# A change to a kernel

A Trainium2 kernel in raw Bass. Each change is traced through the code before it is run; then its result is given, and at the end why.

## The inputs

From the reference program:

~~~python
kernel_name = 'mk_perceiver_d2_seqx_r8_e969d4'
~~~

The reference program's inputs, by name, type and shape:

~~~text
x: float32 [16, 64, 256]
ctx_512: float32 [16, 128, 64]
L0_xattn_Wq: float32 [2048, 256]
L0_xattn_w_kc_q: float32 [16, 128, 192]
L0_xattn_w_kc_kv: float32 [16, 128, 64]
L0_xattn_W_qr: float32 [16, 192, 64]
L0_xattn_W_kr: float32 [16, 64, 64]
L0_xattn_Wo: float32 [256, 2048]
L0_attn_Wq: float32 [256, 256]
L0_attn_Wk: float32 [256, 256]
L0_attn_Wv: float32 [256, 256]
L0_attn_Wo: float32 [256, 256]
L0_ffn_SU_ug: float32 [256]
L0_ffn_SU_dp: float32 [1024]
L0_ffn_Wscale_ug: float32 [2048]
L0_ffn_Wscale_dp: float32 [256]
L0_ffn_W_up: float32 [1024, 256]
L0_ffn_W_gate: float32 [1024, 256]
L0_ffn_W_down: float32 [256, 1024]
L1_xattn_Wq: float32 [256, 256]
L1_xattn_Wkv_expand: float32 [512, 64]
L1_xattn_Wout: float32 [256, 256]
L1_attn_W_qkv: float32 [8192, 256]
L1_attn_W_z: float32 [4096, 256]
L1_attn_W_a: float32 [32, 256]
L1_attn_W_b: float32 [32, 256]
L1_attn_conv_w: float32 [8192, 4]
L1_attn_A_log: float32 [32]
L1_attn_dt_bias: float32 [32]
L1_attn_norm_w: float32 [128]
L1_attn_W_out: float32 [256, 4096]
L1_ffn_gate_w: float32 [32, 256]
L1_ffn_Wg: float32 [32, 96, 256]
L1_ffn_Wu: float32 [32, 96, 256]
L1_ffn_Wd: float32 [32, 256, 96]
~~~

## The kernel

This version passes the check below. Parts that the changes do not touch are left out, as marked.

~~~python
import numpy as np
import concourse.bass as bass
from concourse import mybir
from contextlib import ExitStack
F32 = mybir.dt.float32
ALU = mybir.AluOpType
ACT = mybir.ActivationFunctionType
AX = mybir.AxisListType
P = 128
B, S, D = 16, 64, 256
TILES = B * S // P
DC = D // P
# ... lines 13 to 19 left out
HK, HV, DK = 16, 32, 128
# ... lines 21 to 98 left out
        PS = root.enter_context(nc.psum_tensor("PS", [P, 8, 512], F32))
# ... lines 100 to 122 left out
def phase1(nc, d, sb, semaphores, C, over, X, HT, PS, con, carrier, bn, mv, ve, rstd, hn, kvr, kvT, ctT, TTd, W2, weights, early, b1, q):
# ... lines 124 to 126 left out
    with ExitStack() as ctx:
# ... lines 128 to 151 left out
        with nc.Block() as block:
# ... lines 153 to 299 left out
            def _(a):
                def keep_hT(t):
                    a.wait_ge(s["turned"], t + 1)
                    a.activation(HT[:, :, t * P:(t + 1) * P], PS[:, TILE_BANK[t], 0:D].rearrange("p (c n) -> p c n", c=DC),
                                 ACT.Copy).then_inc(s["hT"], 1)
                def folded(h):
                    u, p = h // 2, h % 2
                    a.wait_ge(s["cf"], h + 1)
                    a.activation(cw[:, u % 2, :, :].rearrange("p k (t r n) -> p k t r n", t=3, r=2)[:, :, :, p, :],
                                 PS[:, 0, 0:DC * CQ].rearrange("p (k t n) -> p k t n", k=DC, t=3), ACT.Copy).then_inc(s["cs"], 1)
                    if p == 1:
                        a.wait_ge(s["wf"], u + 1)
                        a.activation(mw[:, u % 2, :, :], PS[:, 1, 0:3 * DCTX].rearrange("p (t n) -> p t n", t=3), ACT.Copy).then_inc(s["ms"], 1)
                        a.activation(W2[:, u, :], PS[:, 1, D:2 * D], ACT.Copy).then_inc(s["ws"], 1)
# ... lines 314 to 321 left out
                def keep_keys(u, f):
# ... lines 323 to 325 left out
                    a.activation(tts[:, f, :].rearrange("p (b r s) -> p r b s", b=4, r=2),
                                 PS[:, qbank(f, 0):qbank(f, 0) + 2, 0:256].rearrange("p r (b s) -> p r b s", b=4), ACT.Copy).then_inc(s[f"ts{f}"], 1)
# ... lines 328 to 437 left out
def phase2(nc, d, sb, semaphores, C, over, each, X, HT, PS, carrier, bn, mv, ve, rstd, hn, kvr, kvT, ctT, TTd, W2, weights, early, yA, acc, th, b1, q):
# ... lines 439 to 441 left out
    with ExitStack() as ctx:
# ... lines 443 to 478 left out
        wk, wv, wz, wc, wo, nw, wab, al, dtb = early
        with nc.Block() as block:
# ... lines 481 to 492 left out
            def _(pe):
# ... lines 494 to 546 left out
                def project(t, a):
# ... lines 548 to 569 left out
                def scores(t, a):
                    p, n = at(t)
                    pe.wait_ge(s[f"kb{p}"], n * 2 + a + 1)
                    pe.wait_ge(s[f"vv{p}"], (n * 2 + a) * 4 + 4)
                    for c in range(DC):
                        for b in range(2):
                            for r in range(2):
                                rows = slice(64 * r, 64 * r + 64)
                                mm = pe.matmul(PS[64 * b:64 * b + S, 2 * p + r, c * 256:(c + 1) * 256], qT[rows, p, c, b * S:(b + 1) * S],
                                               keys(p)[rows, 2 * c + b, :, :].rearrange("p h s -> p (h s)"), start=True, stop=True)
                    mm.then_inc(s[f"sc{p}"], 1)
# ... lines 581 to 596 left out
                def project_out(t, a):
                    p, n = at(t)
                    wo = aw[:, :, 3 * D:4 * D] if a == 0 else xw[:, :, D:2 * D]
                    pe.wait_ge(s[f"ot{p}"], n * 2 + a + 1)
                    for k in range(DC):
                        mm = pe.matmul(PS[:, 2 * p + 1, 0:D], oT[:, p, k, :], wo[:, k, :], start=(k == 0), stop=(k == DC - 1))
                    mm.then_inc(s[f"out{p}"], 1)
# ... lines 604 to 677 left out
            def _(a):
# ... lines 679 to 687 left out
                def keep_x(t, b):
                    p, n = at(t)
                    a.wait_ge(s[f"tp{p}"], n * 4 + b + 1)
                    a.activation(b1[:, p, b * 1024:(b + 1) * 1024], both(p), ACT.Copy).then_inc(s[f"pt{p}"], 1)
                def keep_context(t):
                    p, n = at(t)
                    for b in range(2):
                        a.wait_ge(s[f"cx{p}"], n * 2 + b + 1)
                        a.activation(ctxT(p)[:, :, b * S:(b + 1) * S], bank(p, b).rearrange("p (g s) -> p g s", s=S),
                                     ACT.Copy).then_inc(s[f"ct{p}"], 1)
                def keep_hT(t, q):
# ... lines 699 to 705 left out
                    elif q == 3:
                        a.activation(HT[:, :, t * P:(t + 1) * P], chunks(x[:, 0:D]), ACT.Copy).then_inc(s[f"hT{p}"], 1)
                    else:
                        a.activation(hT[:, p, :, :], chunks(x[:, 0:D]), ACT.Copy).then_inc(s[f"hT{p}"], 1)
                def keep_qv(t, k):
                    p, n = at(t)
                    a.wait_ge(s[f"qk{p}"], n * 2 + k + 1)
                    a.activation(qT[:, p, :, :], chunks(bank(p, 0)[:, 0:D]), ACT.Copy).then_inc(s[f"q{p}"], 1)
                    a.wait_ge(s[f"vm{p}"], n * 2 + k + 1)
                    for b in range(2):
                        for h in range(2):
                            a.activation(vb[64 * h:64 * h + S, p, b * PAIRS:(b + 1) * PAIRS, h, :],
                                         PS[64 * b:64 * b + S, 2 * p + 1, 0:D].rearrange("p (g h d) -> p g h d", h=2, d=HD)[:, :, h, :],
                                         ACT.Copy).then_inc(s[f"vv{p}"], 1)
# ... lines 720 to 723 left out
                def keep_p(t, k):
                    p, n = at(t)
                    a.wait_ge(s[f"tp{p}"], n * 4 + k + 3)
                    a.activation(b2[:, p, 1024:2048], both(p), ACT.Copy).then_inc(s[f"pt{p}"], 1)
                def keep_o(t, k):
                    p, n = at(t)
                    a.wait_ge(s[f"av{p}"], n * 2 + k + 1)
                    a.activation(oT[:, p, :, :], chunks(bank(p, 0)[:, 0:D]), ACT.Copy).then_inc(s[f"ot{p}"], 1)
                def w_tap(k):
# ... lines 733 to 735 left out
                    a.activation(acc[:, k % 2, :], PS[:, k % 2, :], ACT.Copy, scale=wc[:, 0, 4 * k + 3:4 * k + 4]).then_inc(s["w_tap"], 1)
# ... lines 737 to 739 left out
                def keep_hadamard(t):
                    p, n = at(t)
                    a.wait_ge(s[f"fh{p}"], n + 1)
                    a.activation(qT[:, p, :, :], chunks(bank(p, 1)[:, 0:D]), ACT.Copy, scale=D ** -0.5).then_inc(s[f"fhs{p}"], 1)
                def tanh(t, b):
                    p, n = at(t)
                    a.wait_ge(s[f"ug{p}"], n * 2 + b + 1)
                    a.activation(b2[:, p, b * 512:(b + 1) * 512], bank(p, 1), ACT.Tanh, scale=0.5).then_inc(s[f"th{p}"], 1)
# ... lines 748 to 801 left out
            def _(v):
# ... lines 803 to 817 left out
                def residual(t, q):
                    p, n = at(t)
                    v.wait_ge(s[f"out{p}"], n * 4 + q + 1)
                    v.tensor_tensor(X[:, t, :], X[:, t, :], bank(p, q % 2)[:, 0:D], ALU.add).then_inc(s[f"res{p}"], 1)
# ... lines 822 to 892 left out
                sums_x(5, 0); mask_spread(3, 1); spread_x(5, 1); residual(2, 3); stats(2, 3); sums_x(5, 1); apply(2, 3)
                sums(3, 1); residual(4, 0); stats(4, 0); spread_x(6, 0); apply(4, 0); sums_x(6, 0); spread_x(6, 1)
                residual(3, 3); stats(3, 3); sums_x(6, 1); apply(3, 3); residual(5, 0); stats(5, 0); key_blocks(4, 0)
                apply(5, 0); spread_x(7, 0); mask_spread(4, 0); sums_x(7, 0); spread_x(7, 1); sums(4, 0); key_blocks(5, 0)
                sums_x(7, 1); residual(6, 0); stats(6, 0); mask_spread(5, 0); apply(6, 0); residual(4, 1); stats(4, 1)
                apply(4, 1); sums(5, 0); key_blocks(6, 0); residual(7, 0); stats(7, 0); mask_spread(6, 0); apply(7, 0)
                sums(6, 0); glu(4, 0); residual(5, 1); stats(5, 1); apply(5, 1); key_blocks(7, 0); glu(4, 1)
                mask_spread(7, 0); residual(6, 1); stats(6, 1); residual(4, 2); apply(6, 1); stats(4, 2); sums(7, 0)
                apply(4, 2); glu(5, 0); glu(6, 0); residual(7, 1); stats(7, 1); key_blocks(4, 1); apply(7, 1); glu(6, 1)
                mask_spread(4, 1); glu(5, 1); sums(4, 1); residual(6, 2); stats(6, 2); apply(6, 2); glu(7, 0); residual(5, 2)
                stats(5, 2); apply(5, 2); glu(7, 1); key_blocks(6, 1); key_blocks(5, 1); residual(7, 2); stats(7, 2)
                mask_spread(5, 1); apply(7, 2); residual(4, 3); mask_spread(6, 1); stats(4, 3); sums(5, 1)
                key_blocks(7, 1); apply(4, 3); sums(6, 1); mask_spread(7, 1); residual(5, 3); stats(5, 3); sums(7, 1)
                w_conv(0); residual(6, 3); w_conv(1); stats(6, 3); w_silu(0); apply(5, 3); apply(6, 3); residual(7, 3)
                w_silu(1); stats(7, 3); w_conv(2); apply(7, 3); w_silu(2)
def phase3(nc, d, sb, semaphores, C, over, each, X, HT, PS, carrier, early, yA, acc, th, bn, mv, ve, rstd, hn, wg0):
    TK = B * S
    with ExitStack() as ctx:
        ga = sb(ctx, "ga", [P, TILES, 2 * HV])
        wk, wv, wz, wc, wo, nw, wab, al, dtb = early
# ... lines 913 to 930 left out
        ogT = sb(ctx, "ogT", [P, 2, TK])
        z2 = sb(ctx, "z2", [P, TILES, 2, DK])
# ... lines 933 to 943 left out
        T = sb(ctx, "T", [P, 2, TILES, S])
# ... lines 945 to 951 left out
        s = semaphores(ctx, "ab_mm ab_v ab_a ab_p ab_b ab_g ab_r win vin zin cin oin nin nws pj tap conv th y zz zt z2 u16 qq kk dg nr nm rr gj gm dps e ed et av pd "
                            "d1 sin sub d3 t16 x xs yy tu mt zs ct mss o us ms gz fz og0 og1 ogt ogs wo xa todd wof vt vc zero sx gin nst nrt nap", "p3_")
# ... lines 954 to 959 left out
        LAST = HK - 1
# ... lines 961 to 969 left out
        def wide(b0):
            return PS[:, b0:b0 + 2, :].rearrange("p k n -> p (k n)")
        def bank(k):
            return PS[:, k, :].rearrange("p (n s) -> p n s", s=S)
# ... lines 974 to 980 stand in the diff
            return ZB[m] if j < LAST else (1, 0, 1, 0)[m]
        def wbank(m):
# ... lines 983 to 991 left out
        with nc.Block() as block:
            @block.sync
            def _(sp):
# ... lines 995 to 1002 left out
                def load_out(h):
                    o = KW + VW + ZW
                    sp.dma_start(wo[:, :, :].rearrange("p c n -> p (c n)"), head(h)[:, o:o + 2 * D]).then_inc(s["oin"], 16)
# ... lines 1006 to 1042 left out
                def step(j):
                    h = j + 1
                    if h + 1 < HK:
                        sp.wait_ge(s["conv"], h * 24)
                        load_taps(h + 1)
                        sp.wait_ge(s["pj"], h * NQ + 4)
                        load_kq(h + 1)
                    if h < HK:
                        blocks_out(h)
# ... lines 1052 to 1064 stand in the diff
                for name in ("pj", "tap", "th", "y"):
                    sp.sem_inc(s[name], AHEAD)
                sp.sem_inc(s["conv"], 3 * AHEAD)
# ... lines 1068 to 1074 left out
                for j in range(HK):
# ... lines 1076 to 1078 left out
            def _(pe):
                def project(h, q):
# ... lines 1081 to 1085 left out
                    if h == 0:
                        pe.wait_ge(s["conv"], 3 * PLACE[q] - 3)
                    elif q == 7:
                        pe.wait_ge(s["conv"], h * 24 + 21)
                    elif q >= 2:
                        pe.wait_ge(s["conv"], h * 24 + q * 3 - 3)
                    elif h == 1:
                        pe.wait_ge(s["conv"], (21, 24)[q])
                    elif h == 2:
                        pe.wait_ge(s["conv"], (48, 42)[q])
                    elif h > 2:
                        pe.wait_ge(s["z2"], h * 4 + q - 5)
# ... lines 1098 to 1103 left out
                def project_z(j, m):
# ... lines 1105 to 1110 left out
                    elif j == 0:
                        pe.wait_ge(s["z2"], (1, 3)[m - 2])
                    elif j == LAST:
                        pe.wait_ge(s["z2"], j * 4 + max(0, m - 1))
                    elif m == 1 or m == 3:
                        pe.wait_ge(s["z2"], j * 4 + (m + 1) // 2)
                    else:
                        pe.wait_ge(s["conv"], j * 24 + (42 if m == 0 else 48))
# ... lines 1119 to 1124 left out
                def decay_sums(h):
                    for hv in range(2):
                        pe.wait_ge(s["gm"], h * 2 + hv + 1)
                        if hv == 0 and h == 1:
                            pe.wait_ge(s["e"], 2)
                            pe.wait_ge(s["z2"], 2)
                        elif hv == 0 and h == 2:
                            pe.wait_ge(s["gz"], 1)
                        elif hv == 0 and h > 2:
                            pe.wait_ge(s["xa"], h * 2 - 4)
                        pe.matmul(PS[:, 6 + hv, :], C("after"), flat(gm[:, hv, :, :]), start=True, stop=True).then_inc(s["dps"], 1)
                def scores(h):
                    pe.wait_ge(s["y"], h * NQ + (4 if h > 0 else 5))
                    if h > 0:
                        pe.wait_ge(s["dg"], h * 2)
                    if h > 1:
                        pe.wait_ge(s["ogs"], h * 2 - 2)
# ... lines 1142 to 1155 left out
                def turn_v(h, hv):
                    pe.wait_ge(s["y"], h * NQ + 6 + 2 * hv)
                    if hv == 1:
                        pe.wait_ge(s["vc"], h * 2 + 1)
                    elif h < 2:
                        pe.wait_ge(s["av"], h * 2 + 2)
                        pe.wait_ge(s["pd"], h * 2 + 2)
                    else:
                        pe.wait_ge(s["xa"], h * 2 - 3)
                    for n in range(TILES):
                        mm = pe.transpose(PS[:, 2 + n // 4, (n % 4) * P:(n % 4 + 1) * P], y(2 + hv, 3 + hv, n * P, P)[:, 0, :], C("ident"))
                    mm.then_inc(s["vt"], 1)
                def place(hv, b):
                    return 64 * b if hv == 0 else 64 * (1 - b)
                def cross(j):
                    pe.wait_ge(s["t16"], j * 64 + 64)
                    if j + 1 < HK:
# ... lines 1173 to 1202 left out
                def mix(j):
                    pe.wait_ge(s["pd"], j * 2 + 2)
                    if j == 0:
                        pe.wait_ge(s["z2"], 4)
                    if j + 1 < HK:
                        pe.wait_ge(s["dg"], j * 2 + 3)
                    else:
                        pe.wait_ge(s["ogs"], j * 2)
# ... lines 1211 to 1227 left out
                def outs(j):
                    pe.wait_ge(s["mss"], j * 2 + 2)
                    pe.wait_ge(s["vc"], j * 2 + 2)
                    for n in range(TILES):
                        for b in range(2):
                            for hv in range(2):
                                w = slice(64 * b, 64 * b + S)
                                r = w if hv == 0 else slice(64 * (1 - b), 64 * (1 - b) + S)
                                mm = pe.matmul(PS[w, obank(hv) + n // 4, (n % 4) * P:(n % 4 + 1) * P], Ms[r, hv, n, :], V[r, hv, n, :],
                                               start=True, stop=True)
                                if n == TILES - 1 and b == 1:
# ... lines 1239 to 1250 stand in the diff
                def project_out(g, m):
                    if m == 0:
                        pe.wait_ge(s["ogs"], g * 2 + 2)
                        pe.wait_ge(s["wof"], g + 1)
                        if g + 2 < HK:
                            pe.wait_ge(s["av"], g * 2 + 6)
                            pe.wait_ge(s["pd"], g * 2 + 6)
                    if m == 2 and g < LAST:
                        pe.wait_ge(s["gz"], g * 2 + 3)
                    if m == 2 and g == LAST:
                        pe.wait_ge(s["xa"], g * 2)
                    for w in range(2):
                        n = 2 * m + w
                        for hv in range(2):
                            mm = pe.matmul(PS[:, wbank(m), w * D:(w + 1) * D], ogT[:, hv, n * P:(n + 1) * P], wo[:, hv, :],
                                           start=(hv == 0), stop=(hv == 1))
                    if m % 2:
# ... lines 1268 to 1311 stand in the diff
                        mm = pe.matmul(PS[:, 5, n * 2 * HV:(n + 1) * 2 * HV], HT[:, k, n * P:(n + 1) * P], wab[:, k, :],
                                       start=(k == 0), stop=(k == DC - 1))
                    mm.then_inc(s["ab_mm"], 1)
                project_ab()
                project(0, 1)
                project(0, 3)
                project(0, 5)
                decay_sums(0)
                scores(0)
                project(0, 6)
                project_z(0, 0)
                project(0, 7)
                project_z(0, 1)
                turn_v(0, 0)
                def first():
                    project(1, 0)
                    turn_v(0, 1)
                    project(1, 1)
                    project_z(0, 2)
                    decay_sums(1)
                    project(1, 2)
                    project_z(0, 3)
                    project(1, 3)
                    project(1, 4)
                    cross(0)
                    scores(1)
                    grow(0)
                    project(1, 5)
                    lower_cross(0)
                    mix(0)
                    project(1, 6)
                    correct(0)
                    project(1, 7)
                    outs(0)
                    turn_v(1, 0)
                def last():
                    j, g = LAST, LAST - 1
                    turn_v(j, 1)
                    project_z(j, 0)
                    turn_out(g, 0)
                    project_z(j, 1)
                    turn_out(g, 1)
# ... lines 1354 to 1356 left out
                    project_out(g, 0)
# ... lines 1358 to 1361 left out
                    project_out(g, 1)
                    outs(j)
                    project_out(g, 2)
                    project_out(g, 3)
# ... lines 1366 to 1369 left out
                turn_out(LAST, 0)
                turn_out(LAST, 1)
                for m in range(4):
                    project_out(LAST, m)
            @block.scalar
            def _(a):
                def tap(h, q):
                    c, f = q // 2, q % 2
                    if q == 0:
                        a.wait_ge(s["cin"], h * 16 + 16)
                    a.wait_ge(s["pj"], nth(h, q) + 1)
                    a.wait_ge(s["y"], nth(h, q) - 1)
                    a.activation(acc[:, flows(h, q), :], PS[:, qbank(h, q), :], ACT.Copy, scale=wc[:, h % 2, 4 * c + 3:4 * c + 4]).then_inc(s["tap"], 1)
                def tanh(h, q):
                    a.wait_ge(s["conv"], nth(h, q) * 3 + 3)
                    a.activation(th[:, flows(h, q), :], acc[:, flows(h, q), :], ACT.Tanh, scale=0.5).then_inc(s["th"], 1)
                def tanh_z(j, m):
                    a.wait_ge(s["zz"], j * 4 + m + 1)
                    if j * 4 + m >= 2:
                        a.wait_ge(s["z2"], j * 4 + m - 1)
                    a.activation(thz[:, m % 2, :], PS[:, zbank(j, m), :], ACT.Tanh, scale=0.5).then_inc(s["zt"], 1)
                def decays(h):
                    for hv in range(2):
                        a.wait_ge(s["dps"], h * 2 + hv + 1)
                        if hv == 0 and h > 0:
                            a.wait_ge(s["ed"], h * 2)
                        a.activation(E[:, hv, :, :], bank(6 + hv), ACT.Exp).then_inc(s["e"], 1)
                def keep_X(j):
                    a.wait_ge(s["x"], j * 2 + 1)
                    for c in range(2):
                        a.activation(Xs[:, :, c * SUB:(c + 1) * SUB].rearrange("p (h n) s -> p h n s", h=2),
                                     PS[:, 6:8, 0:256].rearrange("p h (n c s) -> p h n c s", c=2, s=SUB)[:, :, :, c, :], ACT.Copy,
                                     scale=C("rows")[:, c:c + 1]).then_inc(s["xs"], 1)
                def keep_lower(j):
                    a.wait_ge(s["x"], j * 2 + 2)
                    a.activation(flat2(Xs[:, :, :]).rearrange("p (h n) -> p h n", h=2), PS[:, 6:8, 0:256], ACT.Copy, scale=C("rows")[:, 2:3]).then_inc(s["xs"], 1)
                def keep_Z(j):
                    a.wait_ge(s["mt"], j * 2 + 2)
                    a.activation(matrices(Zs[:, :, :, :]), wide(4).rearrange("p (m s) -> p m s", s=S)[:, :, 2 * SUB:S],
                                 ACT.Copy).then_inc(s["zs"], 1)
                def square_o(j, hv):
                    a.wait_ge(s["o"], j * 2 + hv + 1)
                    if j > 0:
                        a.wait_ge(s["ms"], j * 4 - 3 + hv)
                    a.activation(so[:, hv, :], wide(obank(hv)), ACT.Square).then_inc(s["us"], 1)
                def keep_v(h, hv):
                    a.wait_ge(s["vt"], h * 2 + hv + 1)
                    if h > 0:
                        a.wait_ge(s["o"], h * 2 - 2 + hv + 1)
                    if hv == 0:
                        a.activation(flat(V[:, 0, :, :]), wide(2), ACT.Copy).then_inc(s["vc"], 1)
                    else:
                        a.activation(flat(V[64:P, 1, :, :]), wide(2)[0:64, :], ACT.Copy)
                        a.activation(flat(V[0:64, 1, :, :]), wide(2)[64:P, :], ACT.Copy).then_inc(s["vc"], 1)
                def swap_scale(h):
                    a.wait_ge(s["rr"], h * 7 + 5)
                    if h > 1:
                        a.wait_ge(s["mss"], h * 2 - 2)
                    a.activation(skx[64:P, h % 2, :], sk[0:64, h % 2, :], ACT.Copy)
                    a.activation(skx[0:64, h % 2, :], sk[64:P, h % 2, :], ACT.Copy).then_inc(s["sx"], 1)
                def scale_wo(g):
                    a.wait_ge(s["oin"], g * 16 + 16)
                    a.activation(wo[:, :, :], wo[:, :, :], ACT.Copy, scale=nw[:, :]).then_inc(s["wof"], 1)
                def keep_out(g, hv):
# ... lines 1434 to 1486 stand in the diff
                tap(0, 1)
                a.activation(ea, av, ACT.Abs).then_inc(s["ab_a"], 1)
# ... lines 1489 to 1492 left out
                tap(0, 3)
                tanh(0, 1)
                tanh(0, 3)
                tap(0, 5)
                tanh(0, 5)
                decays(0)
                a.wait_ge(s["nin"], 16)
                a.activation(nw[:, :], nw[:, :], ACT.Copy, scale=DK ** -0.5 / 4).then_inc(s["nws"], 1)
                a.wait_ge(s["nws"], 1)
                tap(0, 6)
                tanh(0, 6)
                tanh_z(0, 0)
                tap(0, 7)
                tanh_z(0, 1)
                tanh(0, 7)
                keep_v(0, 0)
                swap_scale(0)
                def first():
                    tap(1, 0)
                    keep_v(0, 1)
                    tap(1, 1)
                    tanh(1, 0)
                    tanh_z(0, 2)
                    decays(1)
                    tap(1, 2)
                    tanh(1, 1)
                    tanh_z(0, 3)
                    tap(1, 3)
                    tanh(1, 2)
                    tap(1, 4)
                    tanh(1, 3)
                    keep_X(0)
                    tanh(1, 4)
                    tap(1, 5)
                    tanh(1, 5)
                    keep_lower(0)
                    keep_Z(0)
                    tap(1, 6)
                    tanh(1, 6)
                    swap_scale(1)
                    tap(1, 7)
                    tanh(1, 7)
                    for hv in range(2):
                        square_o(0, hv)
                    keep_v(1, 0)
                def last():
                    j, g = LAST, LAST - 1
                    keep_v(j, 1)
                    tanh_z(j, 0)
                    keep_out(g, 0)
                    tanh_z(j, 1)
                    keep_out(g, 1)
                    scale_wo(g)
# ... lines 1546 to 1550 left out
                    for hv in range(2):
                        square_o(j, hv)
# ... lines 1553 to 1556 left out
                scale_wo(LAST)
                keep_out(LAST, 0)
            @block.gpsimd
            def _(g):
# ... lines 1561 to 1565 left out
                def decays(h):
                    if h > 0:
                        g.wait_ge(s["dps"], h * 2)
                    for hv in range(2):
                        g.wait_ge(s["gj"], h * 2 + 2)
                        g.tensor_tensor(gm[:, hv, :, :], over(C("upper"), TILES), each(gj[:, h % 2, :, hv], S), ALU.mult).then_inc(s["gm"], 1)
# ... lines 1572 to 1613 left out
                def gates(j):
                    g.wait_ge(s["ms"], j * 4 + 4)
                    g.tensor_tensor(ms[:, :, :].rearrange("p h n -> p (h n)"), ms[:, :, :].rearrange("p h n -> p (h n)"),
                                    C("mhalf")[:, 0:2 * TILES], ALU.pow).then_inc(s["fz"], 1)
                    g.wait_ge(s["fz"], j * 2 + 1)
# ... lines 1619 to 1625 stand in the diff
                g.wait_ge(s["ab_a"], 3)
                g.tensor_scalar(al[:, :], al[:, :], -1.0, None, ALU.mult).then_inc(s["ab_p"], 1)
                g.tensor_scalar(av, av, 0.0, None, ALU.max).then_inc(s["ab_p"], 1)
# ... lines 1629 to 1643 left out
                decays(1)
                substitute(0)
                for j in range(HK):
                    if j > 0:
                        gates(j - 1)
                    if j + 1 < HK:
                        factors(j + 1)
                    if j + 2 < HK:
                        pick(j + 2)
                        decays(j + 2)
# ... lines 1654 to 1656 left out
                    elif j + 1 < HK:
                        clear(j)
                        substitute(j + 1)
                gates(LAST)
# ... lines 1661 to 1663 left out
            def _(v):
                def conv(h, q):
                    c, f = q // 2, q % 2
                    for k in range(3):
                        sh = k + 1
                        a0 = acc[:, flows(h, q), :].rearrange("p (b s) -> p b s", s=S)[:, :, sh:S]
                        p0 = PS[:, qbank(h, q), :].rearrange("p (b s) -> p b s", s=S)[:, :, 0:S - sh]
                        if k == 0:
                            v.wait_ge(s["tap"], nth(h, q) + 1)
                        else:
                            v.wait_ge(s["conv"], nth(h, q) * 3 + k)
                        v.scalar_tensor_tensor(a0, p0, wc[:, h % 2, 4 * c + 2 - k:4 * c + 3 - k], a0, ALU.mult, ALU.add).then_inc(s["conv"], 1)
                def silu(h, q):
                    c, f = q // 2, q % 2
                    v.wait_ge(s["th"], nth(h, q) + 1)
                    if h > 0:
                        if q == 0:
                            v.wait_ge(s["kk"], h)
                        if q == 4 or q == 6:
                            v.wait_ge(s["vt"], h * 2 - 1 + (q - 4) // 2)
                    k = flows(h, q)
                    v.scalar_tensor_tensor((yA, yB)[f][:, c, :], th[:, k, :], 1.0, acc[:, k, :],
                                           ALU.add, ALU.mult).then_inc(s["y"], 1)
                def silu_z(j, m):
                    v.wait_ge(s["zt"], j * 4 + m + 1)
                    v.scalar_tensor_tensor(z2[:, 2 * m:2 * m + 2, :, :].rearrange("p n h c -> p (n h c)"), thz[:, m % 2, :], 1.0,
                                           PS[:, zbank(j, m), :], ALU.add, ALU.mult).then_inc(s["z2"], 1)
                def norms(h):
                    v.wait_ge(s["qq"], h + 1)
                    v.tensor_tensor(dg[:, 1, :, :], bank(4), over(C("eye"), TILES), ALU.mult).then_inc(s["dg"], 1)
                    v.wait_ge(s["kk"], h + 1)
                    v.tensor_tensor(dg[:, 0, :, :], pairs(0), over(C("eye"), TILES), ALU.mult).then_inc(s["dg"], 1)
                    if h > 0:
                        v.wait_ge(s["rr"], h * 7)
                    v.wait_ge(s["dg"], h * 2 + 2)
                    v.tensor_reduce(nm[:, :], matrices(dg[:, :, :, :]), AX.X, ALU.add).then_inc(s["nr"], 1)
                    v.wait_ge(s["nr"], h + 1)
                    v.tensor_scalar(nm[:, :], nm[:, :], 4e-12, None, ALU.max).then_inc(s["nm"], 1)
                def make_A(h, hv):
                    v.wait_ge(s["kk"], h + 1)
                    if h > 1:
                        v.wait_ge(s["mt"], h * 2 - 2)
                    v.wait_ge(s["ed"], h * 2 + hv + 1)
                    v.tensor_tensor(AT[:, h % 2, hv, :, :], pairs(0), Ed[:, hv, :, :], ALU.mult).then_inc(s["av"], 1)
                def make_P(h, hv):
                    v.wait_ge(s["et"], h * 2 + hv + 1)
                    v.tensor_tensor(PT[:, h % 2, hv, :, :], pairs(1), Et[:, hv, :, :], ALU.mult).then_inc(s["pd"], 1)
# ... lines 1711 to 1718 left out
                    scale = (sk, skx)[hv]
                    v.tensor_tensor(Ms[:, hv, :, :], bank(4 + hv), each(scale[:, j % 2, :], S), ALU.mult).then_inc(s["mss"], 1)
                def residual(g, m):
# ... lines 1722 to 1730 stand in the diff
                    v.wait_ge(s["ms"], j * 4 + 2)
# ... lines 1732 to 1789 stand in the diff
                v.tensor_scalar(bv, ps[:, :, HV:2 * HV], -1.0, 80.0, ALU.mult, ALU.min).then_inc(s["ab_v"], 1)
                conv(0, 1)
                conv(0, 3)
                silu(0, 1)
                silu(0, 3)
                v.wait_ge(s["ab_b"], 1)
                v.reciprocal(ga[:, :, HV:2 * HV], eb).then_inc(s["ab_r"], 1)
                conv(0, 5)
                norms(0)
                silu(0, 5)
                conv(0, 6)
                for hv in range(2):
                    make_A(0, hv)
                silu(0, 6)
                for hv in range(2):
                    make_P(0, hv)
                silu_z(0, 0)
                conv(0, 7)
                silu_z(0, 1)
                silu(0, 7)
                def first():
                    conv(1, 0)
                    conv(1, 1)
                    silu(1, 0)
                    silu_z(0, 2)
                    conv(1, 2)
                    silu(1, 1)
                    silu_z(0, 3)
                    conv(1, 3)
                    silu(1, 2)
                    silu(1, 3)
                    conv(1, 4)
                    norms(1)
                    update(0)
                    silu(1, 4)
                    conv(1, 5)
                    silu(1, 5)
                    make_A(1, 0)
                    make_A(1, 1)
                    conv(1, 6)
                    silu(1, 6)
                    make_P(1, 0)
                    make_P(1, 1)
                    for hv in range(2):
# ... lines 1834 to 1840 stand in the diff
                    silu_z(j, 1)
                    update(j)
                    silu_z(j, 2)
                    silu_z(j, 3)
                    for hv in range(2):
# ... lines 1846 to 1858 stand in the diff
                    residual(g, 1)
# ... lines 1860 to 1866 stand in the diff
                    v.memset(carrier[:, :], 0.0)
                    v.bn_aggr(mv[:, t, :], bn[:, t, :]).then_inc(s["nst"], 1)
# ... lines 1869 to 1873 left out
                residual(LAST, 0)
# ... lines 1875 to 1879 left out
                residual(LAST, 1)
# ... lines 1881 to 1883 left out
def phase4(nc, d, sb, semaphores, C, over, each, X, HT, PS, carrier, bn, mv, ve, rstd, hn, wg0, out):
# ... lines 1885 to 1890 left out
    with ExitStack() as ctx:
# ... lines 1892 to 1914 left out
        with nc.Block() as block:
# ... lines 1916 to 2016 left out
            def _(a):
                def keep_hT(f, t, k):
                    n = f * HALF + t
                    a.wait_ge(s["turned"], k + 1 if f == 0 else HALF + k // 2 * 2 + 2)
                    a.activation(HT[:, :, n * P:(n + 1) * P], turned(f, t).rearrange("p (c n) -> p c n", c=DC), ACT.Copy).then_inc(s["hT"], 1)
# ... lines 2022 to 2024 left out
                def keep_weights(f):
                    a.wait_ge(s["wt"], f + 1)
                    a.activation(WB[:, f, :].rearrange("p (t n) -> p t n", t=HALF), weights(f), ACT.Copy, scale=0.5).then_inc(s["wb"], 1)
                def tanh(i):
                    a.wait_ge(s["gu"], i + 1)
                    if i >= 2:
                        a.wait_ge(s["y"], 2 * i - 3)
                    a.activation(th[:, i % 2, :], PS[:, 2 * (i % 2), :], ACT.Tanh, scale=0.5).then_inc(s["th"], 1)
# ... lines 2033 to 2052 left out
            def _(v):
# ... lines 2054 to 2105 left out
                def residual(f, t):
                    x = X[:, f * HALF + t, :]
                    v.wait_ge(s["dt"], f * HALF + t + 1)
                    v.tensor_tensor(x, x, acc(t)[:, 0:D], ALU.add).then_inc(s["res"], 1)
# ... lines 2110 to 2135 left out
def layouts(i):
# ... lines 2137 to 2163 left out
    wo = chunks(T(g["L1_attn_W_out"].T))
# ... lines 2165 to 2195 left out
~~~

## The check

Each version is built for the chip and then run in the instruction-level simulator with its race detector on. The run must end, and the outputs must be finite and agree with the reference within bounds. A version can fail by a data race, a semaphore race, a deadlock, NaN or inf, wrong values, a read of memory that it has not written, or a refusal by the build. The simulator fills memory that was never written with NaN and refuses most reads of bytes that still belong to an earlier tile. The race detector takes semaphore waits and drains, with what follows from them, as order. Queue order serves between TensorE's matmuls and transposes, except in the row-tile case below; on another engine it does not order a compute instruction's write after an earlier compute instruction's read, whatever the distance. It also counts as data races, when nothing orders them, two engines on one PSUM bank and 32-partition quadrant, reads included; two matmuls from different row tiles of one tiling mode into one bank and quadrant; and two Pool instructions in which different Q7 cores both read or both write the same 16 partitions, the cores being counted from each operand's start partition. A wait on an engine's compute instruction covers its earlier compute instructions. Most reads of SBUF or PSUM bytes last written under another tensor's name are refused, padding included.

## Change 1, to the kernel above

~~~diff
--- before.py
+++ after.py
@@ -974,7 +974,7 @@
         def pairs(c):
             return wide(2).rearrange("p (n c t) -> p n c t", c=2, t=S)[:, :, c, :]
         def obank(hv):
-            return 6 if hv == 0 else 4
+            return 4 if hv == 0 else 6
         def zbank(j, m):
             if j == 0:
                 return (5, 7, 5, 5)[m]
@@ -1052,13 +1052,13 @@
                     if h + 1 < HK:
                         sp.wait_ge(s["pj"], h * NQ + 8)
                         load_v(h + 1)
-                    if j > 0:
-                        sp.wait_ge(s["wo"], j * 2)
-                        load_out(j)
                     if h < HK:
                         sp.wait_ge(s["zz"], j * 4 + 4)
                         load_z(h)
                         blocks_in(h)
+                    if j > 0:
+                        sp.wait_ge(s["wo"], j * 2)
+                        load_out(j)
                 for name in ("win", "vin", "zin", "oin", "nin"):
                     sp.sem_inc(s[name], 16)
                 sp.sem_inc(s["cin"], 32)
@@ -1130,6 +1130,7 @@
                             pe.wait_ge(s["z2"], 2)
                         elif hv == 0 and h == 2:
                             pe.wait_ge(s["gz"], 1)
+                            pe.wait_ge(s["us"], 2)
                         elif hv == 0 and h > 2:
                             pe.wait_ge(s["xa"], h * 2 - 4)
                         pe.matmul(PS[:, 6 + hv, :], C("after"), flat(gm[:, hv, :, :]), start=True, stop=True).then_inc(s["dps"], 1)
@@ -1239,12 +1240,12 @@
                                     mm.then_inc(s["o"], 1)
                 def turn_out(g, hv):
                     pe.wait_ge(s[f"og{hv}"], g + 1)
-                    if hv == 0:
+                    if hv == 1:
                         if g < LAST:
                             pe.wait_ge(s["vc"], g * 2 + 4)
                         else:
                             pe.wait_ge(s["xa"], g * 2 - 1)
-                    b0 = 2 if hv == 0 else 4
+                    b0 = 4 if hv == 0 else 2
                     for n in range(TILES):
                         mm = pe.transpose(PS[:, b0 + n // 4, (n % 4) * P:(n % 4 + 1) * P], dl[:, hv, n, :], C("ident"))
                     mm.then_inc(s["ogt"], 1)
@@ -1257,6 +1258,7 @@
                             pe.wait_ge(s["pd"], g * 2 + 6)
                     if m == 2 and g < LAST:
                         pe.wait_ge(s["gz"], g * 2 + 3)
+                        pe.wait_ge(s["us"], g * 2 + 4)
                     if m == 2 and g == LAST:
                         pe.wait_ge(s["xa"], g * 2)
                     for w in range(2):
@@ -1268,44 +1270,32 @@
                         mm.then_inc(s["wo"], 1)
                 def step(j):
                     h, g = j + 1, j - 1
-                    beside, tail = h < HK, g >= 0
-                    if beside:
-                        project(h, 0)
+                    project(h, 0)
+                    project(h, 1)
                     turn_v(j, 1)
-                    if beside:
-                        project(h, 1)
-                        decay_sums(h)
-                        project(h, 2)
-                    if tail:
-                        turn_out(g, 0)
-                    if beside:
-                        project(h, 3)
-                    if tail:
-                        turn_out(g, 1)
+                    decay_sums(h)
+                    project(h, 2)
+                    project(h, 3)
+                    turn_out(g, 0)
+                    turn_out(g, 1)
+                    project(h, 4)
                     cross(j)
-                    if beside:
-                        project(h, 4)
+                    scores(h)
                     grow(j)
-                    if beside:
-                        scores(h)
-                        project(h, 5)
+                    project(h, 5)
+                    project(h, 6)
                     lower_cross(j)
                     mix(j)
-                    if beside:
-                        project(h, 6)
                     project_z(j, 0)
                     correct(j)
-                    if beside:
-                        project(h, 7)
+                    project(h, 7)
+                    outs(j)
                     project_z(j, 1)
                     project_z(j, 2)
                     project_z(j, 3)
-                    outs(j)
-                    if tail:
-                        for m in range(4):
-                            project_out(g, m)
-                    if beside:
-                        turn_v(h, 0)
+                    for m in range(4):
+                        project_out(g, m)
+                    turn_v(h, 0)
                 def project_ab():
                     n = TILES - 1
                     for k in range(DC):
@@ -1434,53 +1424,41 @@
                     a.wait_ge(s["ogt"], g * 2 + hv + 1)
                     if g > 0:
                         a.wait_ge(s["wo"], g * 2)
-                    a.activation(ogT[:, hv, :], wide(2 if hv == 0 else 4), ACT.Copy).then_inc(s["ogs"], 1)
+                    a.activation(ogT[:, hv, :], wide(4 if hv == 0 else 2), ACT.Copy).then_inc(s["ogs"], 1)
                 def step(j):
                     h, g = j + 1, j - 1
-                    beside, tail = h < HK, g >= 0
-                    if beside:
-                        tap(h, 0)
+                    tap(h, 0)
+                    tap(h, 1)
                     keep_v(j, 1)
-                    if beside:
-                        tap(h, 1)
-                        tanh(h, 0)
-                        decays(h)
-                        tap(h, 2)
-                        tanh(h, 1)
-                    if tail:
-                        keep_out(g, 0)
-                    if beside:
-                        tap(h, 3)
-                        tanh(h, 2)
-                    if tail:
-                        keep_out(g, 1)
+                    tanh(h, 0)
+                    tanh(h, 1)
+                    tap(h, 2)
+                    decays(h)
+                    tap(h, 3)
+                    keep_out(g, 0)
+                    tanh(h, 2)
+                    tanh(h, 3)
+                    tap(h, 4)
+                    keep_out(g, 1)
                     keep_X(j)
-                    if beside:
-                        tanh(h, 3)
-                        tap(h, 4)
-                        tap(h, 5)
-                        tanh(h, 4)
-                        tanh(h, 5)
+                    tanh(h, 4)
+                    tap(h, 5)
+                    tap(h, 6)
                     keep_lower(j)
                     keep_Z(j)
-                    if tail:
-                        scale_wo(g)
-                    if beside:
-                        tap(h, 6)
-                        tanh(h, 6)
-                        swap_scale(h)
+                    tanh(h, 5)
                     tanh_z(j, 0)
-                    if beside:
-                        tap(h, 7)
+                    tap(h, 7)
+                    scale_wo(g)
                     tanh_z(j, 1)
-                    if beside:
-                        tanh(h, 7)
+                    square_o(j, 0)
                     tanh_z(j, 2)
+                    tanh(h, 6)
                     tanh_z(j, 3)
-                    for hv in range(2):
-                        square_o(j, hv)
-                    if beside:
-                        keep_v(h, 0)
+                    swap_scale(h)
+                    tanh(h, 7)
+                    square_o(j, 1)
+                    keep_v(h, 0)
                 a.wait_ge(s["ab_v"], 2)
                 a.activation(eb, bv, ACT.Exp).then_inc(s["ab_a"], 1)
                 a.activation(al[:, :], al[:, :], ACT.Exp).then_inc(s["ab_a"], 1)
@@ -1619,7 +1597,7 @@
                     g.tensor_tensor(ms[:, :, :], ms[:, :, :], over(rr[:, j % 2, TILES:2 * TILES], 2), ALU.mult).then_inc(s["fz"], 1)
                     g.wait_ge(s["fz"], j * 2 + 2)
                     for hv in range(2 if j < LAST else 1):
-                        g.wait_ge(s["gz"], j * 2 + hv + 1)
+                        g.wait_ge(s["gz"], j * 2 + 2 - hv)
                         g.tensor_tensor(dl[:, hv, :, :], dl[:, hv, :, :], each(ms[:, hv, :], DK), ALU.mult).then_inc(s[f"og{hv}"], 1)
                 g.wait_ge(s["ab_a"], 1)
                 g.tensor_scalar(eb, eb, 1.0, None, ALU.add).then_inc(s["ab_b"], 1)
@@ -1722,9 +1700,15 @@
                     v.wait_ge(s["wo"], g * 2 + m + 1)
                     v.tensor_tensor(X[:, 4 * m:4 * m + 4, :], X[:, 4 * m:4 * m + 4, :],
                                     PS[:, wbank(2 * m):wbank(2 * m) + 2, :].rearrange("p k (w c) -> p (k w) c", w=2), ALU.add).then_inc(s["xa"], 1)
-                def sum_o(hv):
+                def sum_o(j, hv):
+                    v.wait_ge(s["us"], j * 2 + hv + 1)
+                    if hv == 0 and j > 0:
+                        v.wait_ge(s["fz"], j * 2)
+                        v.wait_ge(s["og1"], j)
                     v.tensor_reduce(ms[:, hv, :], so[:, hv, :].rearrange("p (n c) -> p n c", c=DK), AX.X, ALU.add).then_inc(s["ms"], 1)
-                def gate(hv):
+                def gate(j, hv):
+                    v.wait_ge(s["o"], j * 2 + hv + 1)
+                    v.wait_ge(s["z2"], j * 4 + 4)
                     v.tensor_tensor(dl[:, hv, :, :], wide(obank(hv)).rearrange("p (n c) -> p n c", c=DK),
                                     z2[:, :, hv, :], ALU.mult).then_inc(s["gz"], 1)
                 def level(j):
@@ -1732,58 +1716,44 @@
                     v.tensor_tensor(ms[:, :, :], ms[:, :, :], over(r2[:, j % 2, TILES:2 * TILES], 2), ALU.mult).then_inc(s["ms"], 1)
                     v.wait_ge(s["ms"], j * 4 + 3)
                     v.tensor_scalar(ms[:, :, :], ms[:, :, :], 1.0 / (4 * DK * DK), 1e-6, ALU.mult, ALU.add).then_inc(s["ms"], 1)
-                def gates(j, tail):
-                    v.wait_ge(s["us"], j * 2 + 1)
-                    v.wait_ge(s["z2"], j * 4 + 4)
-                    gate(0)
-                    if j > 0:
-                        v.wait_ge(s["fz"], j * 2)
-                        v.wait_ge(s["og1"], j)
-                    sum_o(0)
-                    v.wait_ge(s["us"], j * 2 + 2)
-                    gate(1)
-                    if tail:
-                        residual(j - 1, 0)
-                    sum_o(1)
-                    level(j)
                 def step(j):
                     h, g = j + 1, j - 1
-                    beside, tail = h < HK, g >= 0
-                    if beside:
-                        conv(h, 0)
-                        conv(h, 1)
-                        silu(h, 0)
-                        conv(h, 2)
-                        silu(h, 1)
-                        conv(h, 3)
-                        silu(h, 2)
-                        silu(h, 3)
+                    conv(h, 0)
+                    conv(h, 1)
+                    silu(h, 0)
+                    silu(h, 1)
+                    conv(h, 2)
+                    conv(h, 3)
+                    silu(h, 2)
+                    silu(h, 3)
+                    conv(h, 4)
+                    norms(h)
                     update(j)
-                    if beside:
-                        conv(h, 4)
-                        norms(h)
-                        silu(h, 4)
-                        conv(h, 5)
-                        silu(h, 5)
-                        conv(h, 6)
-                        make_A(h, 0)
-                        make_A(h, 1)
-                    silu_z(j, 0)
-                    if beside:
-                        silu(h, 6)
-                        conv(h, 7)
-                        make_P(h, 0)
-                        make_P(h, 1)
-                    silu_z(j, 1)
+                    silu(h, 4)
+                    conv(h, 5)
+                    conv(h, 6)
+                    make_A(h, 0)
+                    make_A(h, 1)
                     for hv in range(2):
                         keep_M(j, hv)
-                    if beside:
-                        silu(h, 7)
+                    silu(h, 5)
+                    silu_z(j, 0)
+                    conv(h, 7)
+                    make_P(h, 0)
+                    make_P(h, 1)
+                    silu_z(j, 1)
+                    sum_o(j, 0)
                     silu_z(j, 2)
                     silu_z(j, 3)
-                    gates(j, tail)
-                    if tail:
+                    gate(j, 1)
+                    sum_o(j, 1)
+                    level(j)
+                    silu(h, 6)
+                    if g >= 0:
+                        residual(g, 0)
                         residual(g, 1)
+                    silu(h, 7)
+                    gate(j, 0)
                 ps = PS[:, 5, :].rearrange("p (n h) -> p n h", n=TILES)
                 v.wait_ge(s["ab_mm"], 1)
                 v.tensor_tensor(av, ps[:, :, 0:HV], over(dtb[:, :], TILES), ALU.add).then_inc(s["ab_v"], 1)
@@ -1834,7 +1804,11 @@
                         keep_M(0, hv)
                     conv(1, 7)
                     silu(1, 7)
-                    gates(0, False)
+                    gate(0, 1)
+                    sum_o(0, 0)
+                    sum_o(0, 1)
+                    level(0)
+                    gate(0, 0)
                 def last():
                     j, g = LAST, LAST - 1
                     silu_z(j, 0)
@@ -1846,13 +1820,10 @@
                         keep_M(j, hv)
                     residual(g, 0)
                     for hv in range(2):
-                        v.wait_ge(s["us"], j * 2 + hv + 1)
-                        if hv == 0:
-                            v.wait_ge(s["fz"], j * 2)
-                        sum_o(hv)
+                        sum_o(j, hv)
                     level(j)
-                    for hv in range(2):
-                        gate(hv)
+                    gate(j, 1)
+                    gate(j, 0)
                     v.wait_ge(s["fz"], j * 2 + 2)
                     v.wait_ge(s["gz"], j * 2 + 2)
                     v.tensor_tensor(dl[:, 1, :, :], dl[:, 1, :, :], each(ms[:, 1, :], DK), ALU.mult).then_inc(s["og1"], 1)
@@ -1860,7 +1831,7 @@
                 def keep_second_out():
                     v.wait_ge(s["ogt"], LAST * 2 + 2)
                     v.wait_ge(s["wo"], LAST * 2)
-                    v.tensor_copy(ogT[:, 1, :], wide(4)).then_inc(s["ogs"], 1)
+                    v.tensor_copy(ogT[:, 1, :], wide(2)).then_inc(s["ogs"], 1)
                 def stats(t):
                     v.bn_stats(bn[:, t, :], X[:, t, :]).then_inc(s["nst"], 1)
                     v.wait_ge(s["nst"], 2 * t + 1)
~~~

### Trace

1. Hunks in order.
- `obank`: hv 0 moves to banks 4-5, hv 1 to banks 6-7. Users are `outs`, `square_o` and `gate`.
- Sync `step`: `load_out(j)` with its `wo` wait moves after `load_z`, `blocks_in`.
- PE `decay_sums(2)`: adds `us >= 2`; it writes banks 6, 7.
- PE `turn_out`: hv 0 writes banks 4-5, hv 1 banks 2-3; the `vc`/`xa` wait moves to hv 1.
- PE `project_out`, m = 2: adds `us >= g*2+4`.
- PE, ACT and DVE `step`: reordered, guards dropped but for DVE's `if g >= 0`.
- ACT `keep_out`: reads `wide(4)` for hv 0, `wide(2)` for hv 1.
- Pool `gates`: `gz` wait becomes `j*2+2-hv`.
- DVE `sum_o`, `gate`: take their own waits; `gates` is removed. `gate` waits on `o` and `z2`, not `us`.
- DVE `first`, `last`: `gate(j,1)` precedes `gate(j,0)`.
- `keep_second_out`: reads `wide(2)`.

2. `gz` counts. `gate(j,1)` raises `gz` to 2j+1 and `gate(j,0)` to 2j+2. Pool hv 0 waits `j*2+2`, hv 1 waits `j*2+1`: for j = 0, 2 and 1; for j = 15, hv 0 only, 32. Each names the writer of its half of `dl`. `project_out(g,2)` waits `gz >= 2g+3`, which is `gate(g+1,1)`, the reader of banks 6-7. `decay_sums(2)` waits `gz >= 1`, `gate(0,1)`, also banks 6-7. The counts agree with the new banks.

3. Two readers of `wide(obank(hv))`. ACT: `a.activation(so[:, hv, :], wide(obank(hv)), ACT.Square).then_inc(s["us"], 1)`. DVE: `gate` reads `wide(obank(hv))`. Both cover all 128 partitions of the same two banks. The check counts two engines on one bank and quadrant as a race, reads included. The Trainium skill, page "PSUM — Partial Sum Buffer", reports the same on the chip: a ScalarE read with a VectorE read of one bank and quadrant raises the collision error. The removed `gates` carried `us >= 2j+1` before `gate(0)`, `us >= 2j+2` before `gate(1)`, and `fz`, `og1` after `gate(0)`. The last two moved into `sum_o`. Does anything still order `gate` after `square_o`?

4. DVE `first()`, j = 0: `silu(1, 7)`, `gate(0, 1)`, `sum_o(0, 0)`, `sum_o(0, 1)`, `level(0)`, `gate(0, 0)`.
- `gate(0,1)` waits `o >= 2` and `z2 >= 4`. `o` comes from PE `outs(0)`; `z2` is DVE's own counter.
- The latest printed ACT wait before it is in `silu(1,7)`: `th >= nth(1,7)+1`, raised by `tanh(1,7)`.
- ACT `first()` runs `tap(1,7)`, `tanh(1,7)`, then `square_o(0,0)`, `square_o(0,1)`. A wait covers earlier instructions only, so this one reaches neither square.
- `square_o(0,1)` waits `o >= 2`, and skips the `ms` wait since j = 0. The latest DVE instruction ACT has waited for is in `tanh(1,7)`, `conv >= nth(1,7)*3+3`, which is `conv(1,7)`, ahead of `gate(0,1)` in the DVE stream.
- Could a path run through PE or Pool? `square_o(0,1)` follows `outs(0)`, whose waits are `mss >= 2` and `vc >= 2`. `mss` comes from `keep_M(0, hv)`, ahead of `gate(0,1)`. The waits of `keep_M` are left out, but that instruction precedes `outs(0)`, which precedes both squares, so they cannot name a square.
- The first DVE wait for `us >= 2` is in `sum_o(0,1)`, two calls after `gate(0,1)`.

Both instructions are released by the same value, `o = 2`, and read banks 6-7 with no order in either direction.

5. `gate(0,0)` on banks 4-5 comes after `sum_o(0,0)` with `us >= 1`, so `square_o(0,0)` has completed. That pair is ordered.

6. Middle trips. DVE order: `sum_o(j,0)`, `silu_z(j,2)`, `silu_z(j,3)`, `gate(j,1)`, `sum_o(j,1)`. For j = 1: `sum_o(1,0)` waits `us >= 3`, which is `square_o(1,0)`; `silu_z(1,3)` waits `zt >= 8`, which is `tanh_z(1,3)`. ACT then runs `swap_scale(2)`, `tanh(2,6)` having gone before, `tanh(2,7)`, `square_o(1,1)`. `gate(1,1)` waits `o >= 4`, `z2 >= 8`. `square_o(1,1)` waits `o >= 4` and `ms >= 2`, which is `sum_o(0,1)` of the trip before. `tanh(2,7)` waits on `conv(2,7)`, ahead of `gate(1,1)`. For j = 14 the values are `o >= 30`, `z2 >= 60`, `ms >= 54`, again one trip back. The pair is unordered in every such trip.

7. `last()`, j = 15. Both `sum_o(15, hv)` precede the gates, with `us >= 31` and `us >= 32`. Both gates are covered. The added `og1 >= 15` counts Pool `gates(0..14)`, 15 increments, and `gates(14)` is issued at the start of Pool trip 15 after `ms >= 60` and `gz >= 30`, both from DVE trip 14; it can be met.

8. Is a deadlock met before step 4's pair? Ahead of it, the streams of `first()` on PE and ACT are as printed in the kernel, and DVE differs only from `gate(0,1)` on. `outs(0)` now writes banks 4-5 for hv 0 after `mss >= 2`, which covers `keep_M`'s reads of `bank(4 + hv)`; `keep_Z(0)` also reads `wide(4)`, and the waits of `correct` are left out. Banks 6-7 for hv 1 were last read by `keep_lower(0)`, which ACT issues before `keep_Z(0)`; that link too runs through left-out lines. No new wait stands before the pair.

9. Later waits for cycles, trip j = 1. `square_o(1,0)` needs `o >= 3`; PE now places `outs(1)` after `project(2,7)` and before `project_z(1,1)`, while ACT places `tanh_z(1,1)` before `square_o(1,0)`. `project_z(1,1)` waits `z2 >= 5`, from `silu_z(1,0)`, which needs only `tanh_z(1,0)`. `outs(1)` needs `mss >= 4`; `keep_M(1, hv)` now precedes `silu(2,5)`. `project(2,7)` waits `conv >= 69`, the end of `conv(2,6)`, earlier on DVE. `project_out(0,2)` needs `us >= 4`, from `square_o(1,1)` after `tanh(2,7)` and `swap_scale(2)`, neither of which waits on `project_out`. `scale_wo(0)` waits `oin >= 16`, pre-incremented by sync. For g = 1, `oin >= 32` needs `load_out(1)`, now behind `zz >= 8` and `wo >= 2`, both raised in PE trip 1, a trip ahead. The printed waits show no cycle.

10. `turn_out(g,0)` now writes banks 4-5 after `og0 >= g+1`. Pool raises `og0` after `gz >= 2g+2`, which is `gate(g,0)`, itself after `sum_o(g,0)`; both readers of the old contents are done. `turn_out(g,1)` writes banks 2-3 after `vc >= 2g+4`, which is `keep_v(g+1,1)`, the reader of `wide(2)`. For g = 15, hv 1 waits `xa >= 29`; `wbank` is left out, so the matching wait for banks 4-5 cannot be tested.

11. The dropped guards need 1 ≤ j ≤ 14; the callers of `step` are left out, while `first` and `last` are printed for j = 0 and 15. No new tensor or operand form appears: `keep_second_out` reads banks 2-3, written by `turn_out(15,1)` and waited for with `ogt >= 32`.

12. Weighing. The unordered reads of banks 6-7 by `square_o(j,1)` on ACT and `gate(j,1)` on DVE follow from printed lines, hold on every schedule as a missing order, and are first met in `first()`, before any reordered `step`. The new waits `us >= 2` and `us >= g*2+4` protect only the later PE writers. A cycle in the reordered steps was not found and would come later. The run is expected to stop on a PSUM bank conflict, reported as a data race.

Verdict before the run: it fails with a data race (chance of passing: 4 in 100).

### Result

The version failed with a data race.

~~~text
PsumBankConflict: PSUM bank conflict (core 0): DVE READ(PS) and the earlier Activation READ(PS) both use PSUM bank 6, partitions 0-31, and nothing orders them: the earlier instruction is Activation instruction #427 and engine DVE is only synchronized with Activation instructions through #425.
Prior Instruction I-10870 : ACT Activation wait:S[p3_o]>=2 out=[dt.float32@so_set+1024:[[2048, 128], [1, 1024]]] in=[dt.float32@PS_set+3072:[[4096, 128], [1, 1024]], 0, 1, 0] func=ActivationFunctionType.Square  update:S[p3_us]++1
Current Instruction I-14079 : DVE TensorTensor wait:S[p3_z2]>=4 out=[dt.float32@dl_set+1024:[[2048, 128], [1, 1024]]] in=[dt.float32@PS_set+3072:[[4096, 128], [1, 1024]], dt.float32@z2_set+128:[[2048, 128], [256, 8], [1, 128]]] op=AluOpType.mult  update:S[p3_gz]++1
~~~

## Trying a fix

Step 4 found this: the DVE read with `p3_z2` >= 4 is `gate(0, 1)`, and Activation #427, waiting `p3_o` >= 2, is `square_o(0, 1)`; DVE knows Activation only through #425. Step 6 names the middle trips. `gate` must wait for its own square.

~~~diff
--- before.py
+++ after.py
@@ -1708,5 +1708,5 @@
                     v.tensor_reduce(ms[:, hv, :], so[:, hv, :].rearrange("p (n c) -> p n c", c=DK), AX.X, ALU.add).then_inc(s["ms"], 1)
                 def gate(j, hv):
-                    v.wait_ge(s["o"], j * 2 + hv + 1)
+                    v.wait_ge(s["us"], j * 2 + hv + 1)
                     v.wait_ge(s["z2"], j * 4 + 4)
                     v.tensor_tensor(dl[:, hv, :, :], wide(obank(hv)).rearrange("p (n c) -> p n c", c=DK),
~~~

`us` is raised by the square of the same banks, which itself waited for `o`, so the new wait orders both the PE write and the ACT read in `first`, `step` and `last`. Deadlock risk is small: `sum_o(j, 1)` already waits for the same count right after `gate(j, 1)` in `step`. The reordered trips, resting partly on left-out bank maps and waits, may still hide a second conflict. Chance of passing: 80 in 100.

The patched version failed with a data race.

~~~text
RaceCondition: Single-core race (core 0)
WRITE(z2) without proper synchronization with prior op READ(z2) which is DVE instruction #1463, but this WRITE is only synchronized with DVE instructions through #1462.
Prior Instruction I-15812 : DVE TensorTensor wait:S[p3_z2]>=60 out=[dt.float32@dl_set:[[2048, 128], [1, 1024]]] in=[dt.float32@PS_set+2048:[[4096, 128], [1, 1024]], dt.float32@z2_set:[[2048, 128], [256, 8], [1, 128]]] op=AluOpType.mult  update:S[p3_gz]++1
Current Instruction I-15814 : DVE TensorScalarPtr wait:S[p3_zt]>=61 out=[dt.float32@z2_set:[[2048, 128], [1, 512]]] in=[dt.float32@thz_set:[[1024, 128], [1, 512]], 1, dt.float32@PS_set+512:[[4096, 128], [1, 512]]] op0=AluOpType.add reverse0=False op1=AluOpType.mult reverse1=False apply_transpose=False is_tensor_scalar_addr=False is_scalar_tensor_tensor=True is_tensor_tensor_scan=False negate_second_output=False  update:S[p3_z2]++1
~~~

### A second try, on top of the first

The bank conflict is gone, so the first cause held; a second fault that it hid now shows. The read waiting `p3_z2` >= 60 is `gate(14, 0)`, DVE #1463. The write waiting `p3_zt` >= 61 is `silu_z(15, 0)` in `last()`, ordered only after DVE #1462. The tanh behind that count follows `project_z(15, 0)`, which waits for `z2` >= 60, raised before the gate. The removed `gates` ended with `level`, whose wait on `ms` covered both gates; the change's step now ends with `gate(j, 0)`, with nothing after it. In earlier trips the waits of `conv` on its own counter cover it, but `last()` has no `conv`. A repair must wait for the gate, whose `gz` is 2*14 + 2 = 30, before the first `silu_z` of `last()`; this also covers the later ones.

~~~diff
--- before.py
+++ after.py
@@ -1812,4 +1812,5 @@
                 def last():
                     j, g = LAST, LAST - 1
+                    v.wait_ge(s["gz"], j * 2)
                     silu_z(j, 0)
                     silu_z(j, 1)
~~~

For j = 15 the wait is `gz` >= 30, the value that `gate(14, 0)` raises just before on the same engine, so it orders the write of `z2` and cannot close a cycle. All middle trips have run without a report. What remains is the tail: the swapped banks of `turn_out` and `keep_out`, and `project_out`, in the last trip, whose printed waits agree. A fault resting on left-out lines there, or wrong values, is possible but less likely. Chance of passing: 87 in 100.

The patched version passed the check.

The pass confirms both orders: each gate after its square, and `silu_z(15, 0)` after `gate(14, 0)`; the patched version was not run on a chip. The patch cures both faults and gives up the reading of one bank by both engines at once. The `us` waits in `decay_sums` and `project_out` are now implied by their `gz` waits. That `project_z(15, 0)` takes the `z2 >= 60` branch rests on left-out lines above it.

## Why change 1 failed

By the check, two engines on one PSUM bank and quadrant need an order, reads included; `gates` had a `us` wait before each gate. By the check too, queue order on VectorE does not put a write after an earlier read; `level`, after both gates, supplied that wait. A chip would be harmed when the two PSUM reads overlap (not run): the Trainium skill, "PSUM — Partial Sum Buffer", reports a collision error and mostly wrong read data. Of the write of `z2`, the runs show only that the check refuses it; whether a chip would go wrong there was not run.

The trace in hindsight. Step 4 decided the first result. The runs settle step 8: no deadlock or other race came earlier. Step 6's repeat in middle trips was never reported, since the first run stopped before it and the patched `gate` covers it (`us >= 4` for j = 1, 30 for j = 14). Step 7 covers the gates of `last()` against the squares; the trace left untested the writes of `z2` after a gate's read, the second fault. The pass bears out steps 9 and 10: no cycle, and the swapped banks hold. Steps resting on left-out lines include 2 and 10 (`wbank`), 4, 6 and 9 (`nth`), 8 (waits of `correct`), 11 (callers of `step`).

To carry over. When a helper is split or its waits are rewritten, list every engine that reads the same PSUM bank and check that each ScalarE/VectorE pair on one bank and quadrant is ordered, in either direction, by a wait on the other reader, by a chain of waits that leads to it, or by a drain with what follows from it. Both waiting on the producing matmul's semaphore does not order them. When a read moves to the end of a step, check too that a wait covers it before the next write of each operand, on the same engine and in the last trip as well.
